# A change to a kernel

A Trainium2 kernel in Tile for eight cores. Each change is traced through the code before it is run; then its result is given, and at the end why.

## The reference

~~~python
import numpy as np
import jax
import jax.numpy as jnp
def _softmax(x, axis=-1):
    return jax.nn.softmax(x, axis=axis)
def _gelu(x):
    return jax.nn.gelu(x, approximate=True)
def _silu(x):
    return jax.nn.silu(x)
def _sigmoid(x):
    return jax.nn.sigmoid(x)
def _layernorm(x, axis=-1, eps=1e-05):
    m = jnp.mean(x, axis=axis, keepdims=True)
    v = jnp.var(x, axis=axis, keepdims=True)
    return (x - m) / jnp.sqrt(v + eps)
def _scatter_add(tgt, idx, src, axis=0):
    return tgt.at[idx].add(src)
def _segment_sum(src, seg, n):
    return jax.ops.segment_sum(src, seg, n)
kernel_name = 'mk_seq_preln_d1_jaxref_r8_932339'
def setup_float32(seed: int=0):
    np.random.seed(seed)
    _w = jnp.asarray
    def _L0_attn_setup():
        import jax, jax.numpy as jnp
        import numpy as np
        B, N, D_IN, D_OUT = (4, 256, 128, 128)
        key = jax.random.key(0)
        k = jax.random.split(key, 6)
        x = jax.random.normal(k[0], (B, N, D_IN), dtype=jnp.float32)
        sc_in = 1.0 / np.sqrt(D_IN)
        sc_out = 1.0 / np.sqrt(D_OUT)
        W_spin = jax.random.uniform(k[1], (D_OUT, D_IN), jnp.float32, -sc_in, sc_in)
        b_spin = jax.random.uniform(k[2], (D_OUT,), jnp.float32, -sc_in, sc_in)
        W_global = jax.random.uniform(k[3], (D_OUT, D_OUT), jnp.float32, -sc_out, sc_out)
        W_J = jax.random.uniform(k[4], (D_OUT, D_OUT), jnp.float32, -sc_out, sc_out)
        beta = jnp.ones((1,), dtype=jnp.float32)
        return {'x': x, 'W_spin': W_spin, 'b_spin': b_spin, 'W_global': W_global, 'W_J': W_J, 'beta': beta}
    _L0_attn_in = _L0_attn_setup()
    def _L0_ffn_setup():
        import jax, jax.numpy as jnp
        import numpy as np
        E, K, D, H = (8, 2, 128, 256)
        B, S = (1, 128)
        def _grouped_swiglu(x_sorted, counts, w1, w2, w3):
            if hasattr(jax.lax, 'ragged_dot'):
                gs = counts.astype(jnp.int32)
                h = jax.nn.silu(jax.lax.ragged_dot(x_sorted, w1, gs)) * jax.lax.ragged_dot(x_sorted, w3, gs)
                return jax.lax.ragged_dot(h, w2, gs)
            pos = jnp.arange(x_sorted.shape[0])
            eid = jnp.searchsorted(jnp.cumsum(counts), pos, side='right')
            out = jnp.zeros((x_sorted.shape[0], w2.shape[-1]), x_sorted.dtype)
            for e in range(w1.shape[0]):
                xm = jnp.where((eid == e)[:, None], x_sorted, 0.0)
                he = jax.nn.silu(xm @ w1[e]) * (xm @ w3[e])
                out = out + he @ w2[e]
            return out
        key = jax.random.key(0)
        k0, k1, k2, k3, k4 = jax.random.split(key, 5)
        sD = 1.0 / np.sqrt(D)
        sH = 1.0 / np.sqrt(H)
        return {'hidden_states': jax.random.normal(k0, (B, S, D), jnp.float32), 'gate_w': jax.random.normal(k1, (E, D), jnp.float32) * sD, 'w1': jax.random.normal(k2, (E, D, H), jnp.float32) * sD, 'w2': jax.random.normal(k3, (E, H, D), jnp.float32) * sH, 'w3': jax.random.normal(k4, (E, D, H), jnp.float32) * sD}
    _L0_ffn_in = _L0_ffn_setup()
    _d = {'L0_attn_x': _L0_attn_in['x'], 'L0_attn_W_spin': _L0_attn_in['W_spin'], 'L0_attn_b_spin': _L0_attn_in['b_spin'], 'L0_attn_W_global': _L0_attn_in['W_global'], 'L0_attn_W_J': _L0_attn_in['W_J'], 'L0_attn_beta': _L0_attn_in['beta'], 'L0_ffn_gate_w': _L0_ffn_in['gate_w'], 'L0_ffn_w1': _L0_ffn_in['w1'], 'L0_ffn_w2': _L0_ffn_in['w2'], 'L0_ffn_w3': _L0_ffn_in['w3']}
    _x0 = _d['L0_attn_x']
    _d['L0_attn_x'] = jax.random.normal(jax.random.fold_in(jax.random.key(0), 1), (2, 1024, 128), dtype=_x0.dtype)
    del _x0
    return _d
def reference_float32(L0_attn_x, L0_attn_W_spin, L0_attn_b_spin, L0_attn_W_global, L0_attn_W_J, L0_attn_beta, L0_ffn_gate_w, L0_ffn_w1, L0_ffn_w2, L0_ffn_w3):
    def _L0_attn_ref(x, W_spin, b_spin, W_global, W_J, beta):
        import jax, jax.numpy as jnp
        import numpy as np
        B, N, D_IN, D_OUT = (4, 256, 128, 128)
        s = jnp.einsum('bni,oi->bno', x, W_spin) + b_spin
        mean_field = jnp.mean(s, axis=1, keepdims=True)
        global_influence = jnp.einsum('bmd,od->bmo', mean_field, W_global)
        energy_fields = jnp.einsum('bnd,od->bno', s, W_J)
        scale = 1.0 / jnp.sqrt(jnp.float32(s.shape[2]))
        scores = jnp.einsum('bnd,bmd->bnm', energy_fields, s) * scale
        affinities = jax.nn.softmax(scores, axis=-1)
        local_field = jnp.einsum('bnm,bmd->bnd', affinities, s)
        return jnp.tanh(beta * (s + global_influence + local_field))
    def _L0_ffn_ref(hidden_states, gate_w, w1, w2, w3):
        import jax, jax.numpy as jnp
        import numpy as np
        E, K, D, H = (8, 2, 128, 256)
        B, S = (1, 128)
        def _grouped_swiglu(x_sorted, counts, w1, w2, w3):
            if hasattr(jax.lax, 'ragged_dot'):
                gs = counts.astype(jnp.int32)
                h = jax.nn.silu(jax.lax.ragged_dot(x_sorted, w1, gs)) * jax.lax.ragged_dot(x_sorted, w3, gs)
                return jax.lax.ragged_dot(h, w2, gs)
            pos = jnp.arange(x_sorted.shape[0])
            eid = jnp.searchsorted(jnp.cumsum(counts), pos, side='right')
            out = jnp.zeros((x_sorted.shape[0], w2.shape[-1]), x_sorted.dtype)
            for e in range(w1.shape[0]):
                xm = jnp.where((eid == e)[:, None], x_sorted, 0.0)
                he = jax.nn.silu(xm @ w1[e]) * (xm @ w3[e])
                out = out + he @ w2[e]
            return out
        x = hidden_states.reshape(-1, D)
        N = x.shape[0]
        scores = jax.nn.softmax(x @ gate_w.T, axis=-1)
        top_scores, sel = jax.lax.top_k(scores, K)
        sel_flat = sel.T.reshape(-1)
        scores_flat = top_scores.T.reshape(-1)
        order = jnp.argsort(sel_flat, stable=True)
        tok_sorted = order % N
        scores_sorted = scores_flat[order]
        counts = jnp.bincount(sel_flat, length=E)
        x_sorted = x[tok_sorted]
        y = _grouped_swiglu(x_sorted, counts, w1, w2, w3)
        weighted = y * scores_sorted[:, None]
        out = jnp.zeros((N, D), x.dtype).at[tok_sorted].add(weighted)
        return out.reshape(hidden_states.shape)
    x = L0_attn_x
    x = x + _L0_attn_ref(_layernorm(x, axis=-1), L0_attn_W_spin, L0_attn_b_spin, L0_attn_W_global, L0_attn_W_J, L0_attn_beta)
    x = x + _L0_ffn_ref(_layernorm(x, axis=-1), L0_ffn_gate_w, L0_ffn_w1, L0_ffn_w2, L0_ffn_w3)
    return x
_drawn_inputs = setup_float32
def setup_float32(seed=0):
    import zlib
    import numpy as np
    out = dict(_drawn_inputs(seed))
    spreads = {}
    factors = {'L0_attn_W_J': 3.144}
    for name, (base, spread) in spreads.items():
        noise = np.random.default_rng([zlib.crc32(name.encode()), seed]).standard_normal(out[name].shape)
        drawn = base * np.exp(spread * noise) if base else spread * noise
        out[name] = jnp.asarray(drawn.astype(out[name].dtype))
    for name, factor in factors.items():
        out[name] = (out[name] * factor).astype(out[name].dtype)
    return out
def setup_inputs():
    return {k: jnp.asarray(v).astype(jnp.bfloat16) for k, v in setup_float32(0).items()}
def reference(**inputs):
    out = reference_float32(**{k: v.astype(jnp.float32) for k, v in inputs.items()})
    return jax.tree.map(lambda v: v.astype(jnp.bfloat16), out)
~~~

## The kernel

This version passes the check below.

~~~python
import math
import concourse.bass as bass
from concourse import mybir
from concourse.libnrt import PhysicalAddress, get_dma_mask_from_physical, logical_to_physical_core_id
ACT = mybir.ActivationFunctionType
ALU = mybir.AluOpType
AX = mybir.AxisListType
ET = mybir.EngineType
BF = mybir.dt.bfloat16
F32 = mybir.dt.float32
I32 = mybir.dt.int32
GROUPS = [list(range(8))]
NK, D, NQ, E, H = 1024, 128, 256, 8, 256
EPS = 1e-5
LIM = 50.0
ORDER = """
bn0 bn1 ag0 bn3 ag1 bn2 ve0 ag3 w2624:0 Tw ag2 bn5 pw0 Bmm ve1 WT bn7 Bs bn6 pw1 ag7 w384:4 Hmm nmr0 Amb ag6 n1_ n0_
Tg ve3 bn4 Hs pw3 nmr1 ag5 betaf w128:0 F0 ag4 n3_ n2_ ve2 xT0 TT pw2 nmr3 w576:1 F1 n7_ Amm n6_ GWm SG1 xT1 AT n4_ V0
GW n5_ F3 ST00 sq sk0 F2 xT3 ST10 xT2 EX00 NR MF nm V1 EX10 ST01 mf fl ST11 sk1 EX01 SG2 PV00 sg w256:3 PV01 EX11 IF
rec0 PV10 fd0 PV11 th0 rec1 rs0 fd1 b20 th1 a20 LOAD v20 rs1 p20 b21 a21 n20 v21 w3648:0 T20 p21 x2T0 w704:0 U100 n21
L0 U300 si00 mx0 T21 U101 df0 x2T1 U102 tg0 mk0 hs00 L1 U113 dn0 rc0 U110 mx1 si01 wg0 m300 df1 U112 e10 mk1 G00 tg1
e20 si02 G01 dn1 e30 U103 gm00 si12 U111 rc1 wn0 U301 wg1 gm01 si03 D00 G10 hs01 y00 G11 gm10 U302 si10 m301 U303 gs11
m302 U311 U310 si11 gm11 D02 hs11 m303 D01 U312 hs10 y01 U313 m311 m312 D03 si13 hs13 o0 D12 m310 D11 m313 D10 e11 D13
e21 e31 o1
""".split()
BANK = dict(
    item.split("=")
    for item in """
Bp=1 Tp=0 Hp=2 Gp=4 tp0=5 tp1=6 tp2=4 tp3=2 Ap=3 ST00=5 ST01=1 ST10=6 ST11=4 nrm=3 V0=1 V1=2 gw=7 mfp=7 sgp=0 zp0=5
xp0=7 lp0=2 gb00=2 gb01=1 h100=6 h300=1 yq0=2 h101=4 h301=5 Y=4 h102=5 h302=1 h103=4 h303=5 zp1=3 xp1=0 lp1=3 gb10=0
gb11=4 h110=6 h310=0 h111=3 h311=6 h112=0 h312=1 h113=7 h313=3
""".split()
)
ON = dict(
    item.split("=")
    for item in """
gm11=ACT m300=POOL m301=POOL m310=ACT m311=POOL m313=ACT mf=DVE n0=ACT n3=ACT n6=ACT raw00=1 sg=ACT sk1=DVE xT0=DVE
xT1=DVE xT2=DVE xT3=DVE
""".split()
)
FREE_BANKS = "0123"
def input_shard_spec():
    return {"L0_attn_x": ("core_a", None, None)}
def kernel(tc, ins, outs):
    nc = tc.nc
    PE, DVE, SC, PL, SP = nc.tensor, nc.vector, nc.scalar, nc.gpsimd, nc.sync
    ENG = {"DVE": DVE, "ACT": SC, "POOL": PL}
    x = ins["L0_attn_x"][0]
    out = outs[0]
    with (
        tc.tile_pool(name="sb", bufs=1) as cp,
        tc.tile_pool(name="ps", bufs=1, space=bass.MemoryType.PSUM) as pp,
    ):
        def sb(name, shape, dt=F32):
            return cp.tile(shape, dt, name=name)
        xr = x.rearrange("(c p t) d -> c p t d", c=4, p=128)
        xo = x.rearrange("(c t p) d -> c p t d", c=4, p=128)
        xb = sb("xb", [128, 8, D], BF)
        for arm in tc.SwitchCoreId([ET.SP], n=128):
            own = arm.logical % 4
            for c in range(4):
                SP.dma_start(out=xb[:, 2 * c : 2 * c + 2, :], in_=(xr if c else xo)[(own + c) % 4])
        W = sb("W", [128, D], BF)
        Wg = sb("Wg", [128, D], BF)
        WJ = sb("WJ", [128, D], BF)
        bcol = sb("bcol", [128, 1], BF)
        beta = sb("beta", [128, 1], BF)
        gw = sb("gw", [8, D], BF)
        w1 = sb("w1", [128, E, H], BF)
        w3 = sb("w3", [128, E, H], BF)
        w2 = sb("w2", [128, E, 2, D], BF)
        SP.dma_start(out=bcol[:], in_=ins["L0_attn_b_spin"].rearrange("(p o) -> p o", o=1))
        SP.dma_start(out=Wg[:], in_=ins["L0_attn_W_global"][:, :])
        SP.dma_start(out=gw[:], in_=ins["L0_ffn_gate_w"][:, :])
        SP.dma_start(out=beta[:], in_=ins["L0_attn_beta"].rearrange("(o p) -> o p", o=1).to_broadcast([128, 1]))
        SP.dma_start(out=w1[:], in_=ins["L0_ffn_w1"].rearrange("e d h -> d e h"))
        SP.dma_start(out=w3[:], in_=ins["L0_ffn_w3"].rearrange("e d h -> d e h"))
        SP.dma_start(out=w2[:], in_=ins["L0_ffn_w2"].rearrange("e (p c) d -> p e c d", c=2))
        ones = sb("ones", [128, 512], BF)
        ident = sb("ident", [128, 128], BF)
        nident = sb("nident", [128, 128], BF)
        ident2 = sb("ident2", [128, 128], BF)
        scratch = sb("scratch", [128, 1])
        epst = sb("epst", [128, 1])
        nhalf = sb("nhalf", [128, 2])
        ybuf = nc.dram_tensor("ybuf", [8, 2, 128, D], BF)
        osb = sb("osb", [128, 2, D], BF)
        st, mv, ve, rstd, nmr = sb("st", [128, 8, 6]), sb("mv", [128, 8, 2]), sb("ve", [128, 8]), sb("rstd", [128, 8]), sb("nmr", [128, 8])
        xn = sb("xn", [128, 8, D], BF)
        xnT = sb("xnT", [128, NK], BF)
        sk = sb("sk", [128, 8, D + 1], BF)
        AT = sb("AT", [128, NQ], BF)
        sq = sb("sq", [128, NQ], BF)
        nmax = sb("nmax", [128, 1])
        flag = sb("flag", [128, 1], I32)
        Bs, Hs, WT = sb("Bs", [128, D], BF), sb("Hs", [128, D], BF), sb("WT", [128, D], BF)
        TT = sb("TT", [128, D + 8], BF)
        WgT, gwT = TT[:, 0:D], TT[:, D : D + 8]
        GW = sb("GW", [128, D], BF)
        betaf = sb("betaf", [128, 1])
        mx, mxb = sb("mx", [128, 2, 2]), sb("mxb", [128, 2], BF)
        PT = sb("PT", [128, 2, 8, 128], BF)
        mf = sb("mf", [128, 1], BF)
        sg = sb("sg", [128, 2, D])
        h, th, fld = sb("h", [128, 2, D]), sb("th", [128, 2, D]), sb("fld", [128, 2, D])
        rden = sb("rden", [128, 2])
        st2, mv2, ve2, rs2 = sb("st2", [128, 2, 6]), sb("mv2", [128, 2, 2]), sb("ve2", [128, 2]), sb("rs2", [128, 2])
        x2 = sb("x2", [128, 2, D], BF)
        x2T = sb("x2T", [128, 2, 128], BF)
        sl = sb("sl", [128, 2, 4, 4, 128], BF)
        hh = sb("hh", [128, 2, 4, 4, 128], BF)
        h3s = sb("h3s", [128, 2, 4, 4, 128], BF)
        top, df, tg, dn, ee, mk = (sb(n, [128, 2, 8]) for n in ("top", "df", "tg", "dn", "ee", "mk"))
        es = sb("es", [128, 2])
        wgt = sb("wgt", [128, 2, 8], BF)
        wgn = sb("wgn", [128, 2, 8])
        xg = sb("xg", [128, 2, E, 128], BF)
        gs = sb("gs", [128, 2, E, 128], BF)
        acc = sb("acc", [128, 2, D])
        live = {}
        def ps(name, shape=(128, 512), dt=F32):
            if name not in live:
                live[name] = pp.tile(list(shape), dt, tag=f"bank{BANK[name]}", name=name)
            return live[name]
        def evac(name, dst, src, scale=1.0):
            if ON.get(name, "ACT") == "ACT":
                SC.activation(out=dst, in_=src, func=ACT.Copy, scale=scale)
            elif scale == 1.0:
                DVE.tensor_copy(out=dst, in_=src)
            else:
                DVE.tensor_scalar(out=dst, in0=src, scalar1=scale, scalar2=None, op0=ALU.mult)
        stages = {}
        def stage(name):
            def put(fn):
                stages[name] = fn
                return fn
            return put
        def filler(cols, bank):
            wt = pp.tile([128, 512], F32, tag=f"bank{bank}", name="warm")
            while cols > 0:
                PE.matmul(wt[:, 0 : min(512, cols)], lhsT=ones[:, 0:128], rhs=ones[:, 0 : min(512, cols)], start=True, stop=True)
                cols -= 512
        def q4(ap):
            return ap.rearrange("p (f q) -> p f q", f=4)
        @stage("Bmm")
        def _():
            PE.matmul(ps("Bp")[:, 0:D], lhsT=WJ[:], rhs=W[:], start=True, stop=True)
        @stage("Bs")
        def _():
            evac("Bs", Bs[:], ps("Bp")[:, 0:D])
        @stage("Tw")
        def _():
            PE.transpose(ps("Tp", [128, D], BF)[:], W[:], ident[:])
        @stage("WT")
        def _():
            evac("WT", WT[:], ps("Tp")[:])
        @stage("Hmm")
        def _():
            PE.matmul(ps("Hp", [128, D])[:], lhsT=W[:], rhs=Bs[:], start=True, stop=True)
        @stage("Hs")
        def _():
            evac("Hs", Hs[:], ps("Hp")[:])
        @stage("Tg")
        def _():
            gp = ps("Gp", [128, D + 8], BF)
            PE.transpose(gp[:, 0:D], Wg[:], ident[:])
            PE.transpose(gp[:, D : D + 8], gw[:], ident[0:8, 0:8])
        @stage("TT")
        def _():
            evac("TT", TT[:], ps("Gp")[:])
        @stage("GWm")
        def _():
            PE.matmul(ps("gw", [128, D])[:], lhsT=W[:], rhs=WgT, start=True, stop=True)
        @stage("GW")
        def _():
            evac("GW", GW[:], ps("gw")[:])
        @stage("betaf")
        def _():
            SC.activation(out=betaf[:], in_=beta[:], func=ACT.Copy)
        def ln1(t):
            @stage(f"bn{t}")
            def _():
                DVE.bn_stats(out=st[:, t, :], in_=xb[:, t, :])
            @stage(f"ag{t}")
            def _():
                DVE.bn_aggr(out=mv[:, t, :], in_=st[:, t, :])
            @stage(f"n{t}_")
            def _():
                on = ON.get(f"n{t}", "DVE")
                if on == "ACT":
                    SC.activation(
                        out=xn[:, t, :], in_=xb[:, t, :], func=ACT.Identity, scale=rstd[:, t : t + 1],
                        bias=nmr[:, t : t + 1],
                    )
                else:
                    ENG[on].tensor_scalar(
                        out=xn[:, t, :], in0=xb[:, t, :], scalar1=mv[:, t, 0:1], scalar2=rstd[:, t : t + 1],
                        op0=ALU.subtract, op1=ALU.mult,
                    )
        def ln1_pair(c):
            s2 = slice(2 * c, 2 * c + 2)
            @stage(f"ve{c}")
            def _():
                DVE.tensor_scalar(out=ve[:, s2], in0=mv[:, s2, 1], scalar1=EPS, scalar2=None, op0=ALU.add)
            @stage(f"pw{c}")
            def _():
                PL.tensor_tensor(out=rstd[:, s2], in0=ve[:, s2], in1=nhalf[:], op=ALU.pow)
            @stage(f"nmr{c}")
            def _():
                DVE.scalar_tensor_tensor(
                    out=nmr[:, s2], in0=mv[:, s2, 0], scalar=-1.0, in1=rstd[:, s2], op0=ALU.mult, op1=ALU.mult
                )
            @stage(f"F{c}")
            def _():
                tp = ps(f"tp{c}", [128, 2 * D], BF)
                for i in range(2):
                    PE.transpose(tp[:, i * D : (i + 1) * D], xn[:, 2 * c + i, :], ident[:])
            @stage(f"xT{c}")
            def _():
                evac(f"xT{c}", xnT[:, c * 256 : (c + 1) * 256], ps(f"tp{c}")[:])
        for t in range(8):
            ln1(t)
        for c in range(4):
            ln1_pair(c)
        @stage("Amb")
        def _():
            PE.matmul(ps("Ap", [128, NQ])[:], lhsT=Bs[:], rhs=bcol[:].to_broadcast([128, NQ]), start=True, stop=False)
        @stage("Amm")
        def _():
            PE.matmul(ps("Ap")[:], lhsT=Hs[:], rhs=xnT[:, 0:NQ], start=False, stop=True)
        @stage("AT")
        def _():
            evac("AT", AT[:], ps("Ap")[:], scale=1.0 / math.sqrt(D))
        @stage("sq")
        def _():
            ENG[ON.get("sq", "DVE")].tensor_tensor(out=sq[:], in0=AT[:], in1=AT[:], op=ALU.mult)
        @stage("NR")
        def _():
            PE.matmul(ps("nrm", [128, NQ])[:], lhsT=ones[:, 0:128], rhs=sq[:], start=True, stop=True)
        @stage("nm")
        def _():
            DVE.tensor_reduce(out=nmax[:], in_=ps("nrm")[:], axis=AX.X, op=ALU.max)
        @stage("fl")
        def _():
            DVE.tensor_scalar(out=flag[:], in0=nmax[:], scalar1=LIM * LIM / D, scalar2=None, op0=ALU.is_gt)
        def scoresT(bank, t, b, stop):
            for i in range(4):
                kt = 4 * b + i
                PE.matmul(
                    bank[:, i * 128 : (i + 1) * 128], lhsT=xnT[:, kt * 128 : (kt + 1) * 128],
                    rhs=AT[:, t * 128 : (t + 1) * 128], start=(i == 0), stop=(stop and i == 3), skip_group_check=True,
                )
        def expo(bank, t, b):
            SC.activation(out=PT[:, t, 4 * b : 4 * b + 4, :], in_=q4(bank[:]), func=ACT.Exp)
        def pv(zp, t, b):
            for kt in range(4 * b, 4 * b + 4):
                PE.matmul(zp[:], lhsT=PT[:, t, kt, :], rhs=sk[:, kt, :], start=(kt == 0), stop=(kt == 7))
        def attention(t):
            for b in range(2):
                stages[f"ST{t}{b}"] = lambda t=t, b=b: scoresT(ps(f"ST{t}{b}"), t, b, True)
                stages[f"EX{t}{b}"] = lambda t=t, b=b: expo(ps(f"ST{t}{b}"), t, b)
                stages[f"PV{t}{b}"] = lambda t=t, b=b: pv(ps(f"zp{t}", [128, D + 1]), t, b)
            @stage(f"rec{t}")
            def _():
                DVE.reciprocal(out=rden[:, t : t + 1], in_=ps(f"zp{t}")[:, D : D + 1])
            @stage(f"fd{t}")
            def _():
                DVE.scalar_tensor_tensor(
                    out=fld[:, t, :], in0=ps(f"zp{t}")[:, 0:D], scalar=rden[:, t : t + 1], in1=sg[:, t, :],
                    op0=ALU.mult, op1=ALU.add,
                )
            @stage(f"th{t}")
            def _():
                SC.activation(out=th[:, t, :], in_=fld[:, t, :], func=ACT.Tanh, scale=betaf[:])
            @stage(f"rs{t}")
            def _():
                DVE.tensor_tensor(out=h[:, t, :], in0=th[:, t, :], in1=xb[:, t, :], op=ALU.add)
            @stage(f"b2{t}")
            def _():
                DVE.bn_stats(out=st2[:, t, :], in_=h[:, t, :])
            @stage(f"a2{t}")
            def _():
                DVE.bn_aggr(out=mv2[:, t, :], in_=st2[:, t, :])
            @stage(f"v2{t}")
            def _():
                DVE.tensor_scalar(out=ve2[:, t : t + 1], in0=mv2[:, t, 1:2], scalar1=EPS, scalar2=None, op0=ALU.add)
            @stage(f"p2{t}")
            def _():
                PL.tensor_tensor(out=rs2[:, t : t + 1], in0=ve2[:, t : t + 1], in1=nhalf[:, 0:1], op=ALU.pow)
            @stage(f"n2{t}")
            def _():
                DVE.tensor_scalar(
                    out=x2[:, t, :], in0=h[:, t, :], scalar1=mv2[:, t, 0:1], scalar2=rs2[:, t : t + 1],
                    op0=ALU.subtract, op1=ALU.mult,
                )
            @stage(f"T2{t}")
            def _():
                PE.transpose(ps(f"xp{t}", [128, 128], BF)[:], x2[:, t, :], ident[:])
            @stage(f"x2T{t}")
            def _():
                if ON.get(f"x2T{t}", "DVE") == "DVE":
                    DVE.tensor_copy(out=x2T[:, t, :], in_=ps(f"xp{t}")[:])
                else:
                    SC.activation(out=x2T[:, t, :], in_=ps(f"xp{t}")[:], func=ACT.Copy)
        for t in range(2):
            attention(t)
        def values(g):
            @stage(f"V{g}")
            def _():
                vp = ps(f"V{g}", [128, 4, D])
                for i in range(4):
                    kt = 4 * g + i
                    PE.matmul(vp[:, i, :], lhsT=xnT[:, kt * 128 : (kt + 1) * 128], rhs=WT[:], start=True, stop=True)
            stages[f"sk{g}"] = lambda: evac(f"sk{g}", sk[:, 4 * g : 4 * g + 4, 0:D], ps(f"V{g}")[:])
        for g in range(2):
            values(g)
        @stage("MF")
        def _():
            mp = ps("mfp", [128, 1])
            for kt in range(8):
                PE.matmul(mp[:], lhsT=xn[:, kt, :], rhs=ones[:, 0:1], start=(kt == 0), stop=(kt == 7))
        @stage("mf")
        def _():
            evac("mf", mf[:], ps("mfp")[:], scale=1.0 / NK)
        @stage("SG1")
        def _():
            sp = ps("sgp", [128, 2, D])
            for t in range(2):
                PE.matmul(
                    sp[:, t, :], lhsT=xnT[:, t * 128 : (t + 1) * 128], rhs=WT[:], start=(t == 0), stop=False,
                    skip_group_check=True,
                )
                for rhs in (WgT, ident2[:]):
                    PE.matmul(
                        sp[:, t, :], lhsT=bcol[:].to_broadcast([128, 128]), rhs=rhs, start=False, stop=False,
                        skip_group_check=True,
                    )
        @stage("SG2")
        def _():
            sp = ps("sgp")
            for t in range(2):
                PE.matmul(
                    sp[:, t, :], lhsT=mf[:].to_broadcast([128, 128]), rhs=GW[:], start=False, stop=True,
                    skip_group_check=True,
                )
        @stage("sg")
        def _():
            if ON.get("sg", "DVE") == "DVE":
                DVE.tensor_copy(out=sg[:], in_=ps("sgp")[:])
            else:
                SC.activation(out=sg[:], in_=ps("sgp")[:], func=ACT.Copy)
        @stage("LOAD")
        def _():
            SC.activation(out=scratch[:], in_=epst[:], func=ACT.Silu)
        def safe_softmax():
            for t in range(2):
                banks = [pp.tile([128, 512], F32, tag=f"bank{FREE_BANKS[i]}", name="Ss") for i in range(2)]
                for hf in range(2):
                    PE.matmul(
                        banks[hf][:], lhsT=AT[:, t * 128 : (t + 1) * 128], rhs=xnT[:, hf * 512 : (hf + 1) * 512],
                        start=True, stop=True,
                    )
                    DVE.tensor_reduce(out=mx[:, t, hf : hf + 1], in_=banks[hf][:], axis=AX.X, op=ALU.max)
                DVE.tensor_tensor(out=mxb[:, t : t + 1], in0=mx[:, t, 0:1], in1=mx[:, t, 1:2], op=ALU.max)
                for b in range(2):
                    bank = pp.tile([128, 512], F32, tag=f"bank{FREE_BANKS[b]}", name="STs")
                    scoresT(bank, t, b, False)
                    PE.matmul(
                        q4(bank[:]), lhsT=mxb[:, t : t + 1].to_broadcast([128, 128]),
                        rhs=nident[:].unsqueeze(1).to_broadcast([128, 4, 128]), start=False, stop=True,
                        skip_group_check=True,
                    )
                    expo(bank, t, b)
            for b in range(2):
                pv(ps("zp0"), 0, b)
        def router(t):
            @stage(f"L{t}")
            def _():
                PE.matmul(ps(f"lp{t}", [128, 8])[:], lhsT=x2T[:, t, :], rhs=gwT, start=True, stop=True)
            @stage(f"mx{t}")
            def _():
                DVE.max(out=top[:, t, :], in_=ps(f"lp{t}")[:])
            @stage(f"df{t}")
            def _():
                DVE.tensor_scalar(
                    out=df[:, t, :], in0=ps(f"lp{t}")[:], scalar1=top[:, t, 0:1], scalar2=None, op0=ALU.subtract
                )
            @stage(f"mk{t}")
            def _():
                DVE.tensor_scalar(
                    out=mk[:, t, :], in0=ps(f"lp{t}")[:], scalar1=top[:, t, 1:2], scalar2=2.0, op0=ALU.is_ge, op1=ALU.mult
                )
            @stage(f"tg{t}")
            def _():
                SC.activation(out=tg[:, t, :], in_=df[:, t, :], func=ACT.Tanh, scale=0.5)
            @stage(f"dn{t}")
            def _():
                DVE.tensor_scalar(
                    out=dn[:, t, :], in0=tg[:, t, :], scalar1=-1.0, scalar2=1.0, op0=ALU.mult, op1=ALU.add
                )
            @stage(f"rc{t}")
            def _():
                DVE.reciprocal(out=dn[:, t, :], in_=dn[:, t, :])
            @stage(f"wg{t}")
            def _():
                DVE.scalar_tensor_tensor(
                    out=wgt[:, t, :], in0=dn[:, t, :], scalar=0.5, in1=mk[:, t, :], op0=ALU.subtract, op1=ALU.mult
                )
            @stage(f"e1{t}")
            def _():
                DVE.tensor_scalar(
                    out=ee[:, t, :], in0=dn[:, t, :], scalar1=2.0, scalar2=-1.0, op0=ALU.mult, op1=ALU.add
                )
            @stage(f"e2{t}")
            def _():
                DVE.tensor_reduce(out=es[:, t : t + 1], in_=ee[:, t, :], axis=AX.X, op=ALU.add)
            @stage(f"e3{t}")
            def _():
                DVE.reciprocal(out=es[:, t : t + 1], in_=es[:, t : t + 1])
            @stage(f"wn{t}")
            def _():
                DVE.tensor_scalar(out=wgn[:, t, :], in0=wgt[:, t, :], scalar1=es[:, t : t + 1], scalar2=None, op0=ALU.mult)
        raw = [[p for p in range(4) if ON.get(f"raw{t}{p}") == "1"] for t in range(2)]
        first = {}
        def gates(t, g):
            es4 = [e for p in (2 * g, 2 * g + 1) if p not in raw[t] for e in (2 * p, 2 * p + 1)]
            if not es4:
                return
            n = len(es4)
            sl4 = slice(es4[0], es4[0] + n)
            on = ON.get(f"gm{t}{g}", "DVE")
            @stage(f"G{t}{g}")
            def _():
                gb = ps(f"gb{t}{g}", [128, 4, 128])
                for i, e in enumerate(es4):
                    PE.matmul(
                        gb[:, i, :], lhsT=wgt[:, t, e : e + 1].to_broadcast([128, 128]), rhs=ident[:], start=True, stop=True
                    )
            @stage(f"gs{t}{g}")
            def _():
                SC.activation(out=gs[:, t, sl4, :], in_=ps(f"gb{t}{g}")[:, 0:n, :], func=ACT.Copy)
            @stage(f"gm{t}{g}")
            def _():
                (PL if on == "POOL" else DVE).tensor_tensor(
                    out=xg[:, t, sl4, :], in0=ps(f"gb{t}{g}")[:, 0:n, :] if on == "DVE" else gs[:, t, sl4, :],
                    in1=x2T[:, t, :].unsqueeze(1).to_broadcast([128, n, 128]), op=ALU.mult,
                )
        def mm_up(hp, w, t, p, rhs):
            for i in range(2):
                for c in range(2):
                    PE.matmul(hp[:, 2 * i + c, :], lhsT=w[:, 2 * p + i, c::2], rhs=rhs(2 * p + i), start=True, stop=True)
        def pair(t, p):
            on = ON.get(f"m3{t}{p}", "DVE")
            @stage(f"U1{t}{p}")
            def _():
                mm_up(ps(f"h1{t}{p}", [128, 4, 128]), w1, t, p, lambda e: x2T[:, t, :])
            @stage(f"si{t}{p}")
            def _():
                SC.activation(out=sl[:, t, p], in_=ps(f"h1{t}{p}")[:], func=ACT.Silu)
            @stage(f"U3{t}{p}")
            def _():
                mm_up(
                    ps(f"h3{t}{p}", [128, 4, 128]), w3, t, p,
                    (lambda e: x2T[:, t, :]) if p in raw[t] else (lambda e: xg[:, t, e, :]),
                )
            @stage(f"hs{t}{p}")
            def _():
                SC.activation(out=h3s[:, t, p], in_=ps(f"h3{t}{p}")[:], func=ACT.Copy)
            @stage(f"m3{t}{p}")
            def _():
                (PL if on == "POOL" else DVE).tensor_tensor(
                    out=hh[:, t, p], in0=ps(f"h3{t}{p}")[:] if on == "DVE" else h3s[:, t, p], in1=sl[:, t, p], op=ALU.mult
                )
            @stage(f"D{t}{p}")
            def _():
                for i in range(2):
                    for c in range(2):
                        e = 2 * p + i
                        if p in raw[t]:
                            y = ps(f"yq{t}", [128, 4, D])[:, 2 * raw[t].index(p) + i, :]
                            key, start = f"yq{t}", f"yq{t}" not in first
                        else:
                            y = ps("Y", [128, 2, D])[:, t, :]
                            key, start = "Y", "Y" not in first
                        first[key] = True
                        PE.matmul(
                            y, lhsT=hh[:, t, p, 2 * i + c, :], rhs=w2[:, e, c, :], start=start, stop=(c == 1),
                            skip_group_check=True,
                        )
        def gated_sum(t):
            todo = [e for p in raw[t] for e in (2 * p, 2 * p + 1)]
            for i, e in enumerate(todo):
                @stage(f"y{t}{e}")
                def _(i=i, e=e):
                    DVE.scalar_tensor_tensor(
                        out=acc[:, t, :], in0=ps(f"yq{t}")[:, i, :], scalar=wgn[:, t, e : e + 1],
                        in1=acc[:, t, :] if i else h[:, t, :], op0=ALU.mult, op1=ALU.add,
                    )
            @stage(f"o{t}")
            def _():
                DVE.scalar_tensor_tensor(
                    out=osb[:, t, :], in0=ps("Y")[:, t, :], scalar=es[:, t : t + 1],
                    in1=acc[:, t, :] if todo else h[:, t, :], op0=ALU.mult, op1=ALU.add,
                )
        for t in range(2):
            router(t)
            for g in range(2):
                gates(t, g)
            for p in range(4):
                pair(t, p)
            gated_sum(t)
        with tc.manual_schedule(engines={ET.PE, ET.DVE, ET.Activation, ET.Pool}):
            PL.dma_start(out=W[:], in_=ins["L0_attn_W_spin"][:, :])
            PL.dma_start(out=WJ[:], in_=ins["L0_attn_W_J"][:, :])
            DVE.memset(ones[:], 1.0)
            DVE.memset(epst[:], 0.0)
            PL.affine_select(
                out=ident[:], in_=ones[:, 0:128], pattern=[[-1, 128]], compare_op=ALU.is_equal,
                fill=0.0, base=0, channel_multiplier=1,
            )
            SC.activation(out=scratch[:], in_=epst[:], func=ACT.Exp)
            DVE.memset(nhalf[:], -0.5)
            DVE.memset(sk[:, :, D : D + 1], 1.0)
            DVE.tensor_scalar(out=nident[:], in0=ident[:], scalar1=-1.0, scalar2=None, op0=ALU.mult)
            DVE.tensor_scalar(out=ident2[:], in0=ident[:], scalar1=2.0, scalar2=None, op0=ALU.mult)
            for name in ORDER:
                if name == "IF":
                    unsafe = nc.values_load(
                        flag[0:1, 0:1], engines=[ET.PE, ET.DVE, ET.Activation], min_val=0, max_val=1,
                        skip_runtime_bounds_check_because="a comparison gives 0 or 1",
                    )
                    with tc.If(unsafe > 0):
                        safe_softmax()
                elif name[0] == "w" and ":" in name:
                    cols, bank = name[1:].split(":")
                    filler(int(cols), bank)
                else:
                    stages[name]()
        with tc.collective(replica_groups=GROUPS, shared_outs=[ybuf[:, :, :, :]], sems=2) as cc:
            for arm in tc.SwitchCoreId([ET.Pool], n=128):
                rank = arm.logical % 8
                if rank == 0:
                    total = 0
                    for r in range(1, 8):
                        src = logical_to_physical_core_id(arm.logical + r, arm.node_id_4)
                        total += bin(get_dma_mask_from_physical(src, arm.pa.phys)).count("1")
                    cc.wait_entry_barrier(synchronizes=[ybuf[:, :, :, :]])
                    for t in range(2):
                        cc.wait_inc(cc.sems[t], total, acquire=[ybuf[:, t, :, :]])
                else:
                    dst = logical_to_physical_core_id(arm.logical - rank, arm.node_id_4)
                    pa = PhysicalAddress.from_phys(dst, node_id=arm.node_id_4)
                    for t in range(2):
                        cc.remote_dma(
                            ybuf[rank, t, :, :], osb[:, t, :], remote_sem=cc.sems[t], pid=pa.pnc,
                            routing_id=pa.rid, dma_engine_mask=get_dma_mask_from_physical(arm.pa.phys, dst),
                        )
        orow = out.rearrange("b n d -> (b n) d").rearrange("(r t p) d -> r t p d", r=8, p=128)
        for arm in tc.SwitchCoreId([ET.SP], n=128):
            if arm.logical % 8 == 0:
                SP.dma_start(out=orow[0].rearrange("t p d -> p t d"), in_=osb[:])
                for t in range(2):
                    SP.dma_start(out=orow[1:8, t], in_=ybuf[1:8, t, :, :])
~~~

## The check

Each version is built for the chip and then run in the instruction-level simulator with its race detector on. The run must end, and the outputs must be finite and agree with the reference within bounds. A version can fail by a data race, a semaphore race, a deadlock, NaN or inf, wrong values, a read of memory that it has not written, or a refusal by the build. The simulator fills memory that was never written with NaN and refuses most reads of bytes that still belong to an earlier tile. Tile gives a tile its slot at its first write; tiles of one tag take their slots in the order in which the code first writes them, while other ready work may be reordered; a deadlock over slots is found when the kernel is built.

## Change 1, to the kernel above

~~~diff
--- before.py
+++ after.py
@@ -14,28 +14,26 @@
 EPS = 1e-5
 LIM = 50.0
 ORDER = """
-bn0 bn1 ag0 bn3 ag1 bn2 ve0 ag3 w2624:0 Tw ag2 bn5 pw0 Bmm ve1 WT bn7 Bs bn6 pw1 ag7 w384:4 Hmm nmr0 Amb ag6 n1_ n0_
-Tg ve3 bn4 Hs pw3 nmr1 ag5 betaf w128:0 F0 ag4 n3_ n2_ ve2 xT0 TT pw2 nmr3 w576:1 F1 n7_ Amm n6_ GWm SG1 xT1 AT n4_ V0
-GW n5_ F3 ST00 sq sk0 F2 xT3 ST10 xT2 EX00 NR MF nm V1 EX10 ST01 mf fl ST11 sk1 EX01 SG2 PV00 sg w256:3 PV01 EX11 IF
-rec0 PV10 fd0 PV11 th0 rec1 rs0 fd1 b20 th1 a20 LOAD v20 rs1 p20 b21 a21 n20 v21 w3648:0 T20 p21 x2T0 w704:0 U100 n21
-L0 U300 si00 mx0 T21 U101 df0 x2T1 U102 tg0 mk0 hs00 L1 U113 dn0 rc0 U110 mx1 si01 wg0 m300 df1 U112 e10 mk1 G00 tg1
-e20 si02 G01 dn1 e30 U103 gm00 si12 U111 rc1 wn0 U301 wg1 gm01 si03 D00 G10 hs01 y00 G11 gm10 U302 si10 m301 U303 gs11
-m302 U311 U310 si11 gm11 D02 hs11 m303 D01 U312 hs10 y01 U313 m311 m312 D03 si13 hs13 o0 D12 m310 D11 m313 D10 e11 D13
-e21 e31 o1
+bn1 bn0 ag1 bn3 ag0 bn2 ve0 ag3 w2624:0 Tw ag2 bn4 pw0 Bmm ve1 WT bn7 Bs bn6 pw1 ag7 w384:4 Amb ag4 ag6 nmr0 Hmm bn5
+Tg n0_ ve3 n1_ pw3 ag5 TT n3_ Hs w320:0 F0 ve2 betaf GWm n2_ xT0 pw2 nmr3 n6_ w384:1 F1 GW n7_ Amm xT1 AT n4_ V0 n5_
+F3 ST00 sq sk0 xT3 F2 ST10 xT2 NR EX00 MF nm V1 EX10 ST01 mf sk1 PV00 EX01 SG1 SG2 ST11 fl sg w256:2 PV01 EX11 IF rec0
+PV10 fd0 PV11 th0 rec1 rs0 fd1 b20 th1 a20 LOAD v20 rs1 p20 b21 a21 n20 v21 w3648:0 T20 p21 x2T0 w704:0 L0 U103 n21
+U101 mx0 si03 mk0 T21 U102 df0 x2T1 U100 tg0 si01 L1 U113 dn0 mx1 U111 rc0 si00 mk1 U112 df1 wg0 e10 U110 tg1 si02 e20
+G00 dn1 e30 rc1 G01 si12 wg1 gm00 G10 si13 G11 e11 gm01 gs10 U300 U301 hs00 gm11 gm10 U302 U303 hs01 e21 m300 U313
+si10 m303 U312 m301 D00 hs13 U310 m302 D03 hs12 U311 m310 si11 D02 m313 D01 m312 hs11 D10 o0 D12 e31 m311 D13 D11 o1
 """.split()
 BANK = dict(
     item.split("=")
     for item in """
-Bp=1 Tp=0 Hp=2 Gp=4 tp0=5 tp1=6 tp2=4 tp3=2 Ap=3 ST00=5 ST01=1 ST10=6 ST11=4 nrm=3 V0=1 V1=2 gw=7 mfp=7 sgp=0 zp0=5
-xp0=7 lp0=2 gb00=2 gb01=1 h100=6 h300=1 yq0=2 h101=4 h301=5 Y=4 h102=5 h302=1 h103=4 h303=5 zp1=3 xp1=0 lp1=3 gb10=0
-gb11=4 h110=6 h310=0 h111=3 h311=6 h112=0 h312=1 h113=7 h313=3
+Bp=1 Tp=0 Hp=3 Gp=4 tp0=5 tp1=7 tp2=5 tp3=4 Ap=2 ST00=3 ST01=1 ST10=6 ST11=3 nrm=7 V0=1 V1=4 gw=6 mfp=2 sgp=0 zp0=5
+xp0=2 lp0=6 gb00=1 gb01=7 h100=5 h300=0 Y=3 h101=1 h301=1 h102=3 h302=2 h103=4 h303=5 zp1=7 xp1=0 lp1=7 gb10=5 gb11=3
+h110=4 h310=1 h111=6 h311=4 h112=0 h312=0 h113=2 h313=7
 """.split()
 )
 ON = dict(
     item.split("=")
     for item in """
-gm11=ACT m300=POOL m301=POOL m310=ACT m311=POOL m313=ACT mf=DVE n0=ACT n3=ACT n6=ACT raw00=1 sg=ACT sk1=DVE xT0=DVE
-xT1=DVE xT2=DVE xT3=DVE
+gm10=POOL m300=ACT m301=POOL m311=ACT m312=ACT m313=POOL mf=DVE n0=ACT n7=ACT sg=ACT sk1=DVE xT1=DVE xT2=DVE xT3=DVE
 """.split()
 )
 FREE_BANKS = "0123"
@@ -59,7 +57,7 @@
         for arm in tc.SwitchCoreId([ET.SP], n=128):
             own = arm.logical % 4
             for c in range(4):
-                SP.dma_start(out=xb[:, 2 * c : 2 * c + 2, :], in_=(xr if c else xo)[(own + c) % 4])
+                SP.dma_start(out=xb[:, 2 * c : 2 * c + 2, :], in_=xr[(own + c) % 4])
         W = sb("W", [128, D], BF)
         Wg = sb("Wg", [128, D], BF)
         WJ = sb("WJ", [128, D], BF)
@@ -73,6 +71,9 @@
         SP.dma_start(out=Wg[:], in_=ins["L0_attn_W_global"][:, :])
         SP.dma_start(out=gw[:], in_=ins["L0_ffn_gate_w"][:, :])
         SP.dma_start(out=beta[:], in_=ins["L0_attn_beta"].rearrange("(o p) -> o p", o=1).to_broadcast([128, 1]))
+        xq = sb("xq", [128, 2, D], BF)
+        for arm in tc.SwitchCoreId([ET.SP], n=128):
+            SP.dma_start(out=xq[:], in_=xo[arm.logical % 4])
         SP.dma_start(out=w1[:], in_=ins["L0_ffn_w1"].rearrange("e d h -> d e h"))
         SP.dma_start(out=w3[:], in_=ins["L0_ffn_w3"].rearrange("e d h -> d e h"))
         SP.dma_start(out=w2[:], in_=ins["L0_ffn_w2"].rearrange("e (p c) d -> p e c d", c=2))
@@ -81,6 +82,7 @@
         nident = sb("nident", [128, 128], BF)
         ident2 = sb("ident2", [128, 128], BF)
         scratch = sb("scratch", [128, 1])
+        opened = sb("opened", [128, 1])
         epst = sb("epst", [128, 1])
         nhalf = sb("nhalf", [128, 2])
         ybuf = nc.dram_tensor("ybuf", [8, 2, 128, D], BF)
@@ -88,6 +90,8 @@
         st, mv, ve, rstd, nmr = sb("st", [128, 8, 6]), sb("mv", [128, 8, 2]), sb("ve", [128, 8]), sb("rstd", [128, 8]), sb("nmr", [128, 8])
         xn = sb("xn", [128, 8, D], BF)
         xnT = sb("xnT", [128, NK], BF)
+        xnq = xnT[:, 0:NQ].rearrange("d (t p) -> d p t", t=2)
+        xqT = sb("xqT", [128, 2, 128], BF)
         sk = sb("sk", [128, 8, D + 1], BF)
         AT = sb("AT", [128, NQ], BF)
         sq = sb("sq", [128, NQ], BF)
@@ -227,7 +231,7 @@
             PE.matmul(ps("Ap", [128, NQ])[:], lhsT=Bs[:], rhs=bcol[:].to_broadcast([128, NQ]), start=True, stop=False)
         @stage("Amm")
         def _():
-            PE.matmul(ps("Ap")[:], lhsT=Hs[:], rhs=xnT[:, 0:NQ], start=False, stop=True)
+            PE.matmul(ps("Ap")[:], lhsT=Hs[:], rhs=xnq, start=False, stop=True)
         @stage("AT")
         def _():
             evac("AT", AT[:], ps("Ap")[:], scale=1.0 / math.sqrt(D))
@@ -274,7 +278,7 @@
                 SC.activation(out=th[:, t, :], in_=fld[:, t, :], func=ACT.Tanh, scale=betaf[:])
             @stage(f"rs{t}")
             def _():
-                DVE.tensor_tensor(out=h[:, t, :], in0=th[:, t, :], in1=xb[:, t, :], op=ALU.add)
+                DVE.tensor_tensor(out=h[:, t, :], in0=th[:, t, :], in1=xq[:, t, :], op=ALU.add)
             @stage(f"b2{t}")
             def _():
                 DVE.bn_stats(out=st2[:, t, :], in_=h[:, t, :])
@@ -324,10 +328,11 @@
             evac("mf", mf[:], ps("mfp")[:], scale=1.0 / NK)
         @stage("SG1")
         def _():
+            PL.tensor_copy(out=xqT[:], in_=xnT[:, 0:NQ].rearrange("d (p t) -> d t p", t=2))
             sp = ps("sgp", [128, 2, D])
             for t in range(2):
                 PE.matmul(
-                    sp[:, t, :], lhsT=xnT[:, t * 128 : (t + 1) * 128], rhs=WT[:], start=(t == 0), stop=False,
+                    sp[:, t, :], lhsT=xqT[:, t, :], rhs=WT[:], start=(t == 0), stop=False,
                     skip_group_check=True,
                 )
                 for rhs in (WgT, ident2[:]):
@@ -521,6 +526,7 @@
             SC.activation(out=scratch[:], in_=epst[:], func=ACT.Exp)
             DVE.memset(nhalf[:], -0.5)
             DVE.memset(sk[:, :, D : D + 1], 1.0)
+            DVE.memset(opened[:], 0.0)
             DVE.tensor_scalar(out=nident[:], in0=ident[:], scalar1=-1.0, scalar2=None, op0=ALU.mult)
             DVE.tensor_scalar(out=ident2[:], in0=ident[:], scalar1=2.0, scalar2=None, op0=ALU.mult)
             for name in ORDER:
@@ -536,7 +542,7 @@
                     filler(int(cols), bank)
                 else:
                     stages[name]()
-        with tc.collective(replica_groups=GROUPS, shared_outs=[ybuf[:, :, :, :]], sems=2) as cc:
+        with tc.collective(replica_groups=GROUPS, shared_outs=[ybuf[:, :, :, :], opened[:]], sems=2) as cc:
             for arm in tc.SwitchCoreId([ET.Pool], n=128):
                 rank = arm.logical % 8
                 if rank == 0:
~~~

### Trace

1. The hunks, in order.
 - `ORDER`, `BANK` and `ON`: new stage order, new PSUM banks for most tiles, `raw00` gone (so no `yq0`, `y00`, `y01`, `wn0`, `wn1`), and `gs10`, `hs12` and others added.
 - `xb` load: slot c=0 now uses `xr` instead of `xo`.
 - New SBUF tile `xq` [128,2,128] BF, loaded from `xo` on SP.
 - New `opened` [128,1] F32, with a memset, added to `shared_outs`.
 - New `xnq` view of `xnT[:, 0:NQ]`; new tile `xqT` [128,2,128] BF.
 - `Amm`: rhs becomes `xnq`.
 - `rs{t}`: residual read from `xq`.
 - `SG1`: a Pool copy into `xqT`, then lhsT becomes `xqT[:, t, :]`.

2. Stages in `ORDER`: is any producer missing or late?
 - `n0=ACT` and `n7=ACT` read `nmr` columns 0 and 7. `nmr0` comes before `n0_` and `nmr3` before `n7_`.
 - Statistics: `ag1`/`ag0` precede `ve0`, `ag3`/`ag2` precede `ve1`, `ag4`/`ag5` precede `ve2`, and `ag7`/`ag6` precede `ve3`.
 - `gm10=POOL` needs `gs10`, which is listed earlier. `m300`, `m301`, `m311`, `m312` and `m313` read `h3s`; `hs00`, `hs01`, `hs11`, `hs12` and `hs13` all precede them.
 - `gm00`, `gm01`, `gm11`, `m302`, `m303` and `m310` are on DVE and read PSUM directly. Pool therefore never gets a PSUM operand.
 - With `raw` empty, `todo` is empty and `o{t}` takes `h` as `in1`. `wgn` is never read. `D00` to `D03` precede `o0`, and all four `D1x` precede `o1`. Closed.

3. Banks: does a new tile get written before the old one's last reader appears in the order?
 - Bank 0: `Tp` (WT), filler, `sgp` (sg), fillers, `xp1` (x2T1), `h112` (si12), `h300` (hs00), `h312` (hs12).
 - Bank 1: `Bp` (Bs), filler, `V0` (sk0), `ST01` (EX01), `h101` (si01), `gb00` (gm00), `h301` (hs01), `h310` (m310).
 - Bank 2: `Ap` (AT), `mfp` (mf), filler, `xp0` (x2T0), `h113` (si13), `h302` (m302).
 - Bank 3: `Hp` (Hs), `ST00` (EX00), `ST11` (EX11), `h102` (si02), `gb11` (gm11), `Y` from `D00` to `o1`.
 - Bank 4: filler, `Gp` (TT), `tp3` (xT3), `V1` (sk1), `h103` (si03), `h110` (si10), `h311` (hs11).
 - Bank 5: `tp0` (xT0), `tp2` (xT2), `zp0` (rec0, fd0), `h100` (si00), `gb10` (gs10), `h303` (m303).
 - Bank 6: `gw` (GW), `ST10` (EX10), `lp0` (mx0, mk0, df0), `h111` (si11).
 - Bank 7: `tp1` (xT1), `nrm` (nm), `zp1` (rec1, fd1), `lp1` (mx1, mk1, df1), `gb01` (gm01), `h313` (hs13).
 In each list the reader is named before the next writer. At `IF`, banks 0 to 3 hold only tiles already evacuated, so `safe_softmax` can take them. No slot cycle appears.

4. Accumulation flags: `Y` starts once, at `D00`. The first t=1 matmul, in `D10`, has no start. The Trainium skill's PSUM page says a start clears the bits of the whole bank over the written quadrants, so t=1's columns are overwritten on their first matmul and then added to. `Ap` is started by `Amb`, and `Hmm`, between `Amb` and `Amm`, is in bank 3. Closed.

5. Token order of `xb`. `xr` is `"(c p t) d -> c p t d"`, so slot t of partition p holds local row 2p+t for c=0 too. `F0` transposes `xn[:, i, :]` into columns `i*D`, and `xT0` writes them to `xnT`. Hence `xnT` column t*128+p is row 2p+t: column 0 is row 0, column 1 is row 2, column 2 is row 4, column 127 is row 254, column 128 is row 1.

6. Does `Amm` give queries in natural order? `xnq` is `"d (t p) -> d p t"`, so element 2p+t reads column t*128+p, which is row 2p+t. Stream element 0 is row 0, element 1 reads column 128 (row 1), element 2 reads column 1 (row 2), and element 255 reads column 255 (row 255). `AT` column j is therefore row j. The 256 streamed elements match 256 outputs. Whether the builder accepts a [128,128,2] rhs against a two-dimensional output is not shown by the code.

7. Keys and values: `scoresT` and `values` use the same `xnT` tiles, and the attention sum and `MF` do not depend on key order. `xq` comes from `xo`, partition p, slot t = row t*128+p, the natural order that `AT` and `orow` use. Its load precedes `rs0` and writes all bytes read. Closed.

8. Does `xqT` hold natural order for `SG1`? The copy is `PL.tensor_copy(out=xqT[:], in_=xnT[:, 0:NQ].rearrange("d (p t) -> d t p", t=2))`. So `xqT[d,t,p]` takes `xnT` column 2p+t.
 - t=0, p=0: column 0, row 0. Right.
 - t=0, p=1: column 2, row 4. Row 1 is needed, which sits in column 128.
 - t=0, p=64: column 128, row 1. Row 64 is needed, which sits in column 32.
 - t=1, p=0: column 1, row 2. Row 128 is needed, which sits in column 64.
 - t=1, p=127: column 255, row 255. Right.
 The columns are already split by parity, and this view splits them by parity again instead of interleaving them. Almost every token receives another token's row.

9. Does anything undo that permutation? `SG1` puts `xqT[:, t, :]` as lhsT, so output partition p is token t*128+p by position. `fd{t}` adds `sg[:, t, :]` to the attention sum from `AT` columns in natural order, and `rs{t}` adds natural `xq`. Nothing compensates. The term s of the reference's tanh argument comes from the wrong token.

10. Size of the error: layer-normed x has unit variance and `W_spin` is uniform within 1/sqrt(128), so s has variance about 128·(1/128)/3 = 1/3. Swapping tokens changes the tanh argument by about 0.8 rms, and the residual stream and routing change with it. That is far beyond bf16 rounding, and the values stay finite.

11. Legality and order of the copy: Pool reads and writes SBUF only, both bf16. `xT0` and `xT1` precede `SG1`, and Tile orders the copy after `xT0`, which writes the columns it reads, and before the matmuls. Pool is among the `manual_schedule` engines. No hang follows.

12. `opened` is written by its memset before the collective lists it. Only the build's rules on an SBUF tile in `shared_outs` are out of sight. `wait_entry_barrier` still names `ybuf`, and the remote writes and `total` are unchanged.

13. Forecast: the certain fault is the `xqT` permutation, on every schedule and every core. A refusal over `opened` or the three-dimensional rhs is only possible. Wrong values should come first.

Verdict before the run: it gives wrong values (chance of passing: 3 in 100).

### Result

The version gave wrong values.

~~~text
AssertionError: relative error 6.090586e-01 > 2e-2
assert 0.6090586038154583 < 0.02
~~~

## Trying a fix

Step 8 found this: the view `"d (p t) -> d t p"` feeds `SG1` rows of other tokens, and steps 9 and 10 carry them to the output, hence relative error 0.609 against 0.02. The `xqT` copy must interleave the two halves of `xnT`, as `xnq` does.

~~~diff
--- before.py
+++ after.py
@@ -329,5 +329,8 @@
         @stage("SG1")
         def _():
-            PL.tensor_copy(out=xqT[:], in_=xnT[:, 0:NQ].rearrange("d (p t) -> d t p", t=2))
+            PL.tensor_copy(
+                out=xqT[:].rearrange("d t (p s) -> d t p s", s=2),
+                in_=xnT[:, 0:NQ].rearrange("d (s t p) -> d t p s", s=2, t=2),
+            )
             sp = ps("sgp", [128, 2, D])
             for t in range(2):
~~~

Output element (t, p, s) is row t*128+2p+s, and its source column s*128+t*64+p holds row 2(t*64+p)+s, the same row. All 256 columns are written once, in the same place in the Pool order. The shapes are both [128, 2, 64, 2], within three free dimensions. The remaining risks are a refusal of this view and a second fault behind the wrong values, such as one over `opened`; both look small. Chance of passing: 92 in 100.

The patched version passed the check.

The run confirms that the new views cure the wrong values, within the check's bounds; the patched version was not run on a chip. One Pool copy still does the work, so no order was added and no part of the change was given up. `xnq` could also have served as the source: it already reads the rows in natural order, so `xqT` would be written in its plain column order. The doubts about the view and about `opened` did not come true.

## Why change 1 failed

The deciding rule is the meaning of the two views, and it comes from the code: splitting by parity columns that are already split does not interleave them. The kernel before the change loaded c=0 through `xo`, so the first 256 columns of `xnT`, the ones `SG1` reads, were already natural and needed no reordering. A chip would compute the same wrong sums, since the addressing is fixed in the instruction; not run.

The trace in hindsight. Step 8 decided it, with step 5 giving the layout it rests on and step 9 showing that nothing undoes the permutation. The sample columns and rows recount correctly. "Almost every token" is 252 of 256 per core: only positions 0, 85, 170 and 255 come out right. The variance 1/3 and the 0.8 rms of step 10 also recount. These slips touch nothing that decides the case. Step 1 says that stages besides `gs10` and `hs12` were added to `ORDER` and ties the absence of `wn1` to `raw00`; those two are the only stages added, and `wn1` was not in the earlier `ORDER` either. Step 3 leaves out the filler `w2624:0`, which writes bank 0 before `Tp`.

Steps 6 and 12 left two things to the builder: the [128,128,2] rhs of `Amm`, and the SBUF tile `opened` in `shared_outs`. The runs settle both for the build and simulator: the failing version reached the comparison, and the patched version keeps both lines and passes. The trace named no second fault, and none showed.

To carry over. When a load's token order changes and a copy is added to restore it, write down which row each column holds and carry a few positions, such as 0, 1, 64 and 128, through both views of the copy; a split and an interleave by the same factor are inverses and easy to exchange.
